# A change to a kernel

A Trainium2 kernel in Tile for eight cores. Each change is traced through the code before it is run; then its result is given, and at the end why.

## The inputs

From the reference program:

~~~python
kernel_name = 'mk_seq_preln_d1_jaxref_r8_e00280'
~~~

The reference program's inputs, by name, type and shape, before any split over the cores:

~~~text
L0_attn_x: bfloat16 [4, 1024, 128]
L0_attn_w_qkv: bfloat16 [128, 384]
L0_attn_b_qkv: bfloat16 [384]
L0_attn_w_out: bfloat16 [128, 128]
L0_attn_b_out: bfloat16 [128]
L0_attn_w1_rpe: bfloat16 [1, 32]
L0_attn_b1_rpe: bfloat16 [32]
L0_attn_w2_rpe: bfloat16 [32, 16]
L0_attn_b2_rpe: bfloat16 [16]
L0_ffn_router_w: bfloat16 [8, 128]
L0_ffn_w_gate: bfloat16 [8, 128, 256]
L0_ffn_w_up: bfloat16 [8, 128, 256]
L0_ffn_w_down: bfloat16 [8, 256, 128]
~~~

## The kernel

This version passes the check below. Parts that the changes do not touch are left out, as marked.

~~~python
import contextlib
import numpy as np
import concourse.bass as bass
from concourse import mybir
F32 = mybir.dt.float32
BF16 = mybir.dt.bfloat16
U32 = mybir.dt.uint32
ACT = mybir.ActivationFunctionType
ALU = mybir.AluOpType
ET = mybir.EngineType
H = 16
COPY01 = ()
ON_POOL01 = ()
ON_POOL23 = ()
KEPT = 4
LMAX = float(np.log1p(1023.0))
POOL_UNITS = (16, 26, 29, 33, 35, 48, 50, 52, 54, 56)
POOL_AV = (19, 29, 33, 36, 38, 52, 54, 56, 58, 60)
TR = 896
NW = 640
def input_shard_spec():
    return {}
def _bf16(a):
    import ml_dtypes
    return np.asarray(a, np.float32).astype(ml_dtypes.bfloat16)
def _consts(nc):
    def grp(off):
        r = np.concatenate([np.arange(NW) + off, np.arange(NW) + 512 + off]).astype(np.float32)
        rel = (np.sign(r) * np.log1p(np.abs(r))).astype(np.float32)
        return np.repeat(rel.reshape(2, 1, NW), 32, axis=1).reshape(64, NW)
    r = np.arange(2048, dtype=np.float32) - 1023
    rels = (np.sign(r) * np.log1p(np.abs(r))).astype(np.float32).reshape(1, 2048)
# ... lines 33 to 36 left out
    pack = np.concatenate(
        [np.eye(128, dtype=np.float32), hm, np.tile(np.arange(8, dtype=np.float32), (128, 1))], axis=1
    )
    z = np.zeros((128, 128))
    return (
        nc.inline_tensor(np.ascontiguousarray(relc), name="relc"),
        nc.inline_tensor(np.ascontiguousarray(pack), name="cpack"),
# ... lines 44 to 47 left out
def _rep(ap, n):
    return bass.AP(ap.tensor, ap.offset, [[0, n]] + [list(d) for d in ap.ap])
def kernel(tc, ins, outs):
    nc = tc.nc
# ... lines 52 to 55 left out
    fr_d = nc.dram_tensor("fr", [16, 2048], F32)
    eg_d = [nc.dram_tensor("eg0", [32, NW], BF16), nc.dram_tensor("eg1", [32, NW], BF16)]
    with contextlib.ExitStack() as es:
        cst = es.enter_context(tc.tile_pool(name="cst", bufs=1))
        wk = es.enter_context(tc.tile_pool(name="wk", bufs=3))
        pp = es.enter_context(tc.tile_pool(name="pp", bufs=16))
        pq = es.enter_context(tc.tile_pool(name="pq", bufs=4))
        ps = es.enter_context(tc.tile_pool(name="ps", bufs=3, space=bass.MemoryType.PSUM))
        pm = es.enter_context(tc.tile_pool(name="pm", bufs=1, space=bass.MemoryType.PSUM))
        po = es.enter_context(tc.tile_pool(name="po", bufs=1, space=bass.MemoryType.PSUM))
        mano = es.enter_context(contextlib.ExitStack())
        mano.enter_context(tc.manual_schedule(engines={ET.DVE, ET.Pool, ET.SP}))
        def psS(dtype=F32):
            return ps.tile([128, 1024 if dtype == F32 else 2048], dtype, tag="S", name="S")
        def psM(dtype=F32):
            return pm.tile([128, 512 if dtype == F32 else 1024], dtype, tag="M", name="M")
        def ct(shape, dtype, name):
            return cst.tile(shape, dtype, name=name)
# ... lines 74 to 82 left out
        def load_x(row, n0, n1):
            nc.sync.dma_start(
                out=xt[:, n0:n1, :],
                in_=xf[bass.ds(row, 128 * (n1 - n0)), :].rearrange("(n p) c -> p n c", p=128),
            )
# ... lines 88 to 140 left out
        def rpe_weights():
            for c in range(4):
                s = slice(32 * c, 32 * c + 32)
                nc.vector.tensor_copy(out=w2b[s, c % 2, :], in_=w2c[s, :])
            nc.vector.tensor_copy(out=b2f[:], in_=b2c[:])
            nc.gpsimd.tensor_copy(out=w2h[:], in_=w2b[:])
# ... lines 147 to 149 left out
        def bias_hid(reg, rel):
            s = slice(64 * reg, 64 * reg + 64)
            nc.scalar.activation(out=hid[s, :], in_=rel, func=ACT.Relu, scale=w1f[s, :], bias=b1f[s, :])
        def bias_hid1():
            s = slice(64, 128)
            nc.gpsimd.tensor_scalar(
                out=hid[s, :], in0=relt[s, :], scalar1=w1f[s, :], scalar2=b1f[s, :], op0=ALU.mult, op1=ALU.add
            )
            nc.gpsimd.tensor_scalar(out=hid[s, :], in0=hid[s, :], scalar1=0.0, scalar2=None, op0=ALU.max)
        def bias_mm0(f, a, b):
            for c in range(a, b):
                nc.tensor.matmul(
                    out=f[0:32, 128 * c : 128 * c + 128],
                    lhsT=w2b[0:64].rearrange("p a b -> p (a b)"),
                    rhs=hid[0:64, 128 * c : 128 * c + 128],
                    start=True,
                    stop=True,
                )
        hhi = ct([128, NW], BF16, "hhi")
        hlo = ct([128, NW], BF16, "hlo")
        def bias_split():
            s = slice(64, 128)
            nc.gpsimd.tensor_copy(out=hhi[s, :], in_=hid[s, :])
            nc.gpsimd.tensor_tensor(out=hlo[s, :], in0=hid[s, :], in1=hhi[s, :], op=ALU.subtract)
        def bias_mm_split(a, b):
            s = slice(64, 128)
            f = psM()
            for i, hh in enumerate((hhi, hlo)):
                nc.tensor.matmul(
                    out=f[0:32, 0 : b - a],
                    lhsT=w2h[s].rearrange("p a b -> p (a b)"),
                    rhs=hh[s, a:b],
                    start=(i == 0),
                    stop=(i == 1),
                )
            return f
        def bias_exp(reg, f, a=0, b=NW):
            nc.scalar.activation(out=egs[reg][:, a:b], in_=f[0:32, 0 : b - a], func=ACT.Exp, bias=b2f[:])
        def bias_out(reg):
            (nc.sync, nc.scalar)[reg].dma_start(out=eg_d[reg][:, :], in_=egs[reg][:])
        def table(reg, c0, c1, h0=0, h1=H):
            g = c0 // 512
            src = eg_d[reg][16 * g + h0 : 16 * g + h1, c0 - 512 * g : c1 - 512 * g]
            src = bass.AP(src.tensor, src.offset, [[1, 128]] + [list(d) for d in src.ap])
            nc.sync.dma_start(out=tab[reg][:, h0:h1, c0:c1], in_=src)
# ... lines 195 to 200 left out
        def ln_st(a, b):
            for n in range(a, b):
                nc.vector.bn_stats(out=st[:, n, :], in_=xt[:, n, :])
        def ln_mv(a, b):
            for n in range(a, b):
                nc.vector.bn_aggr(out=mv[:, n, :], in_=st[:, n, :])
        def ln_bn(a, b):
            ln_st(a, b)
            ln_mv(a, b)
        def ln_rstd(a, b):
            nc.vector.tensor_scalar(
                out=ve[:, a:b], in0=mv[:, a:b, 1], scalar1=1e-5, scalar2=None, op0=ALU.add
            )
            nc.gpsimd.tensor_tensor(out=rstd[:, a:b], in0=ve[:, a:b], in1=nhalf[:, a:b], op=ALU.pow)
        def ln_apply(a, b, eng=None):
            for n in range(a, b):
                (eng or nc.vector).tensor_scalar(
                    out=xn[:, n, :],
                    in0=xt[:, n, :],
                    scalar1=mv[:, n, 0:1],
                    scalar2=rstd[:, n : n + 1],
                    op0=ALU.subtract,
                    op1=ALU.mult,
                )
        def ln_transpose(a, b):
            tp = psM(BF16)
            for n in range(a, b):
                nc.tensor.transpose(out=tp[:, 128 * (n - a) : 128 * (n - a) + 128], in_=xn[:, n, :], identity=identj)
            return tp
        KT = ct([128, 1024], BF16, "KT")
        qT = ct([128, 512], BF16, "qT")
# ... lines 232 to 234 left out
        def mm_k(ps_, a, b):
            nc.tensor.matmul(out=ps_, lhsT=wqkv[:, 128:256], rhs=xnT[:, 128 * a : 128 * b], start=True, stop=True)
        def mm_q(ps_, a, b):
            nc.tensor.matmul(out=ps_, lhsT=wqkv[:, 0:128], rhs=xnT[:, 128 * a : 128 * b], start=True, stop=True)
        def mm_v(ps_, a, b):
            for n in range(a, b):
                nc.tensor.matmul(
                    out=ps_[:, 128 * (n - a) : 128 * (n - a) + 128],
                    lhsT=xnT[:, 128 * n : 128 * n + 128],
                    rhs=wqkv[:, 256:384],
                    start=True,
                    stop=True,
                )
        def ev_q(ps_, a, b):
            n = b - a
            if a:
                nc.vector.tensor_scalar(
                    out=qT[:, 128 * a : 128 * b].rearrange("p (n c) -> p n c", n=n),
                    in0=ps_.rearrange("p (n c) -> p n c", n=n)[:, :, ::-1],
                    scalar1=bf[:],
                    scalar2=None,
                    op0=ALU.add,
                )
                return
            nc.scalar.activation(
                out=qT[:, 128 * a : 128 * b].rearrange("p (n c) -> p n c", n=n),
# ... lines 261 to 264 left out
        def ev_v(ps_, a, b):
            nc.vector.tensor_copy(
                out=vaug[:, a:b, :, 0:8].rearrange("p n h d -> p (n h) d"),
                in_=ps_.rearrange("p (m d) -> p m d", d=8),
            )
        def heads_mask(o):
            h = slice(8 * o, 8 * o + 8)
            src = hcol[:, h].rearrange("p (h c) -> p h c", c=1).to_broadcast([128, 8, 128])
            nc.scalar.copy(out=hm01[:, h, :], in_=src)
        def q_mask(o, qt, eng=None):
            h = slice(8 * o, 8 * o + 8)
            q = qT[:, 128 * qt : 128 * qt + 128].rearrange("p (o c) -> p o c", o=1)
            (eng or nc.vector).tensor_tensor(
                out=qexp[:, h, qt, :], in0=q.to_broadcast([128, 8, 128]), in1=hm01[:, h, :], op=ALU.mult
            )
        O_tiles = {}
        gens, head01, gsb = [], [], []
        pend_mul, pend_av, pend_pool = [], [], []
        def kb_of(kp_, k):
            return (3, 7)[kp_ // 2] - 2 * (kp_ % 2) - k
        def unit_qk(qt, kp_, k, o):
            S = psS()
            kb = kb_of(kp_, k)
            for i in range(2):
                nc.tensor.matmul(
                    out=S[:, 512 * i : 512 * i + 512],
                    lhsT=KT[:, 128 * kb : 128 * kb + 128],
                    rhs=qexp[:, 8 * o + 4 * i : 8 * o + 4 * i + 4, qt, :],
                    start=True,
                    stop=True,
                )
            return S
        def unit_exp(qt, kp_, k, o, S):
            P = pp.tile([128, 8, 128], BF16, tag="P", name="P")
            nc.scalar.activation(out=P[:], in_=S[:], func=ACT.Exp, scale=float(1.0 / np.sqrt(8.0)))
            pend_mul.append(((qt, kp_, k, o), P))
        def do_mul(pool=False):
            key, P = pend_mul.pop(-1 if pool else 0)
            qt, kp_, k, o = key
            c0 = 128 * (qt + 2 * (kp_ % 2) + k)
            (nc.gpsimd if pool else nc.vector).tensor_tensor(
                out=P[:], in0=P[:], in1=tab[kp_ // 2][:, 8 * o : 8 * o + 8, c0 : c0 + 128], op=ALU.mult
            )
            (pend_pool if pool else pend_av).append((key, P))
        av_count = {}
        def do_av(pend=None):
            (qt, kp_, k, o), P2 = (pend or pend_av).pop(0)
            if qt not in O_tiles:
                O_tiles[qt] = po.tile([128, H, 9], F32, tag="O", name="O")
                av_count[qt] = 0
            O = O_tiles[qt]
# ... lines 316 to 326 left out
            if av_count[qt] == 16:
                norm(O_tiles.pop(qt), onp[:, qt, :].rearrange("p (h d) -> p h d", h=H))
                if qt % 2:
                    gens.append(head(qt - 1, onp[:, qt - 1 : qt + 1, :], xtb[:, qt - 1 : qt + 1, :], qt == 3))
                    if qt == 1:
                        head01.append(gens[-1])
        onp = ct([128, 4, 128], BF16, "onp")
        x2s = ct([128, 4, 128], F32, "x2s")
        x2h = ct([128, 4, 2, 128], BF16, "x2h")
        xTb = ct([128, 4, 128], BF16, "xTb")
        xg = ct([128, 8, 4, 128], BF16, "xg")
        def norm(O, on):
            rec = wk.tile([128, H], F32, name="rec")
            nc.vector.reciprocal(out=rec[:], in_=O[:, :, 8])
            nc.vector.tensor_tensor(
                out=on,
                in0=O[:, :, 0:8],
                in1=rec[:].rearrange("p (h o) -> p h o", o=1).to_broadcast([128, H, 8]),
                op=ALU.mult,
            )
        def head(q, on, xres, last):
            cp = nc.scalar.copy if last else nc.vector.tensor_copy
            two = lambda ap: ap.rearrange("p (n c) -> p n c", n=2)
            t1 = psM(BF16)
# ... lines 351 to 353 left out
            onT = wk.tile([128, 256], BF16, name="onT")
# ... lines 355 to 362 left out
            st2 = wk.tile([128, 2, 6], F32, name="st2")
            mv2 = wk.tile([128, 2, 2], F32, name="mv2")
# ... lines 365 to 367 left out
            rs2 = wk.tile([128, 2], F32, name="rs2")
            ve2 = wk.tile([128, 2], F32, name="ve2")
            nc.vector.tensor_scalar(out=ve2[:], in0=mv2[:, :, 1], scalar1=1e-5, scalar2=None, op0=ALU.add)
            nc.gpsimd.tensor_tensor(out=rs2[:], in0=ve2[:], in1=nhalf[:, 0:2], op=ALU.pow)
            yield
            xn2 = wk.tile([128, 2, 128], F32, name="xn2")
# ... lines 374 to 385 left out
            xTf = wk.tile([128, 256], F32, name="xTf")
            cp(out=xTf[:], in_=t2[:, 0:256])
            nc.gpsimd.tensor_copy(out=xTb[:, q : q + 2, :], in_=two(xTf[:]))
            lp = psM()
            for j in range(2):
# ... lines 391 to 394 left out
            lg = wk.tile([128, 16], F32, name="lg")
            nc.vector.tensor_copy(out=lg[:], in_=lp[:, 0:16])
            mx = wk.tile([128, 2, 8], F32, name="mx")
            ix = wk.tile([128, 2, 8], U32, name="ix")
# ... lines 399 to 401 left out
            ex = wk.tile([128, 2, 2], F32, name="ex")
            nc.gpsimd.tensor_tensor(out=ex[:], in0=inve[:], in1=mx[:, :, 0:2], op=ALU.pow)
            ixf = wk.tile([128, 2, 2], F32, name="ixf")
            nc.vector.tensor_copy(out=ixf[:], in_=ix[:, :, 0:2])
            e0 = wk.tile([128, 2, 2, 8], F32, name="e0")
# ... lines 407 to 413 left out
            sg = wk.tile([128, 2, 2], F32, name="sg")
            sm = wk.tile([128, 2, 1], F32, name="sm")
            nc.vector.tensor_scalar(out=sg[:], in0=ex[:], scalar1=1.0, scalar2=None, op0=ALU.add)
            nc.vector.reciprocal(out=sg[:], in_=sg[:])
            nc.vector.scalar_tensor_tensor(
                out=sm[:], in0=sg[:, :, 0:1], scalar=1e-10, in1=sg[:, :, 1:2], op0=ALU.add, op1=ALU.add
            )
            nc.vector.reciprocal(out=sm[:], in_=sm[:])
            nc.vector.tensor_tensor(out=sg[:], in0=sg[:], in1=sm[:].to_broadcast([128, 2, 2]), op=ALU.mult)
            nc.vector.tensor_tensor(
                out=e0[:].rearrange("p n k e -> p (n k) e"),
                in0=e0[:].rearrange("p n k e -> p (n k) e"),
                in1=sg[:].rearrange("p n (k o) -> p (n k) o", o=1).to_broadcast([128, 4, 8]),
                op=ALU.mult,
            )
            ge = wk.tile([128, 2, 8], BF16, name="ge")
            nc.vector.tensor_tensor(out=ge[:], in0=e0[:, :, 0, :], in1=e0[:, :, 1, :], op=ALU.add)
            if last:
                yield 1
            def gates(gb, half_, j):
                for i in range(4):
                    nc.tensor.matmul(
                        out=gb[:, 128 * i : 128 * i + 128],
                        lhsT=ge[:, j, 4 * half_ + i : 4 * half_ + i + 1].to_broadcast([128, 128]),
                        rhs=identb,
                        start=True,
                        stop=True,
                    )
            def gated(gb, half_, j, via=False):
                if via:
                    gs = wk.tile([128, 512], BF16, name="gsb")
                    nc.scalar.copy(out=gs[:], in_=gb[:, 0:512])
                    gb = gs
                nc.vector.tensor_tensor(
                    out=xg[:, 4 * half_ : 4 * half_ + 4, q + j, :],
                    in0=gb[:, 0:512].rearrange("p (e t) -> p e t", e=4),
                    in1=xTb[:, q + j : q + j + 1, :].to_broadcast([128, 4, 128]),
                    op=ALU.mult,
                )
            def residual():
                nc.gpsimd.tensor_copy(out=x2h[:, q : q + 2, 0, :], in_=x2s[:, q : q + 2, :])
                nc.gpsimd.tensor_tensor(
                    out=x2h[:, q : q + 2, 1, :],
                    in0=x2s[:, q : q + 2, :],
                    in1=x2h[:, q : q + 2, 0, :],
                    op=ALU.subtract,
                )
            if last:
                residual()
                yield 2
                def pair_gates(gb, i):
                    for c in range(4):
                        e, j = 2 * i + c // 2, c % 2
                        nc.tensor.matmul(
                            out=gb[:, 128 * c : 128 * c + 128],
                            lhsT=ge[:, j, e : e + 1].to_broadcast([128, 128]),
                            rhs=identb,
                            start=True,
                            stop=True,
                        )
                s_ = psS()
                for i, gb in enumerate((psM()[:], s_[:, 0:512], s_[:, 512:1024], None)):
                    gb = psM()[:] if gb is None else gb
                    pair_gates(gb, i)
                    gs = pq.tile([128, 512], BF16, tag="uc", name="gsb")
                    nc.scalar.copy(out=gs[:], in_=gb)
                    gsb.append(gs)
                return
            for half_ in range(2):
                for j in range(2):
                    gb = psM()
                    gates(gb, half_, j)
                    yield
                    gated(gb, half_, j)
            residual()
        def pairs(ap, b):
            return ap.rearrange("p (m b) -> p b m", b=2)[:, b, :]
        u01 = ct([128, KEPT, 512], BF16, "u01")
        def up(out, q, e):
            for k in range(2):
                nc.tensor.matmul(
                    out=out[:, 256 * k : 256 * k + 256],
                    lhsT=wu[:, e, 128 * k : 128 * k + 128],
                    rhs=xg[:, e, q : q + 2, :].rearrange("p n t -> p (n t)"),
                    start=True,
                    stop=True,
                )
        def ups(q=0):
            for e in range(KEPT):
                ub = psM()
                up(ub, q, e)
                yield
                nc.vector.tensor_copy(out=u01[:, e, :], in_=ub[:])
        def silus(q, i):
            g = psS()
            for jj in range(4):
                nc.tensor.matmul(
                    out=g[:, 256 * jj : 256 * jj + 256],
                    lhsT=wg[:, 2 * i + jj // 2, 128 * (jj % 2) : 128 * (jj % 2) + 128],
                    rhs=xTb[:, q : q + 2, :].rearrange("p n t -> p (n t)"),
                    start=True,
                    stop=True,
                )
            th = pp.tile([128, 2, 512], BF16, tag="P", name="th")
            nc.scalar.activation(out=th[:].rearrange("p a b -> p (a b)"), in_=g[:], func=ACT.Silu)
            return th
        def ups23(ths, copies):
            for i in range(4):
                ths.append(silus(2, i))
                ub = psS()
                for c in range(2):
                    e = 2 * i + c
                    u = ub[:, 512 * c : 512 * c + 512]
                    for k in range(2):
                        nc.tensor.matmul(
                            out=u[:, 256 * k : 256 * k + 256],
                            lhsT=wu[:, e, 128 * k : 128 * k + 128],
                            rhs=xTb[:, 2:4, :].rearrange("p n t -> p (n t)"),
                            start=True,
                            stop=True,
                        )
                for c in range(2):
                    u = ub[:, 512 * c : 512 * c + 512]
                    e = 2 * i + c
                    if e in copies:
                        uc = pq.tile([128, 512], BF16, tag="uc", name="uc")
                        nc.scalar.copy(out=uc[:], in_=u)
                        u = uc[:]
                    eng = nc.gpsimd if e in ON_POOL23 else nc.vector
                    eng.tensor_tensor(out=ths[i][:, c, :], in0=ths[i][:, c, :], in1=u, op=ALU.mult)
        def ffn(q, Y, yout, ths, gates=None):
            cnt = [0]
            def acc(lhs, rhs, last):
                for b in range(2):
                    nc.tensor.matmul(
                        out=Y[:, 128 * b : 128 * b + 128],
                        lhsT=pairs(lhs, b),
                        rhs=rhs,
                        start=(cnt[0] == 0),
                        stop=last,
                        skip_group_check=True,
                    )
                    cnt[0] += 1
            for j in range(2):
                for hl in range(2):
                    acc(identbj[:, (384, 256)[j] : (384, 256)[j] + 256], x2h[:, q + j, hl, :], False)
            ubs = {}
            slot = [None]
            def ahead(n):
                for e in range(KEPT, 8):
                    if e in ubs or len(ubs) >= n:
                        continue
                    i = len(ubs)
                    if i % 2 == 0:
                        slot[0] = psS()
                    ubs[e] = slot[0][:, 512 * (i % 2) : 512 * (i % 2) + 512]
                    up(ubs[e], q, e)
            hTs = []
            for e in range(8):
                hT = pq.tile([128, 512], BF16, tag="hT", name="hT")
                if gates:
                    nc.vector.tensor_tensor(
                        out=hT[:].rearrange("p (k t) -> p k t", k=2),
                        in0=ths[e // 2][:, e % 2, :].rearrange("p (k t) -> p k t", k=2),
                        in1=gates[e // 2][:, 256 * (e % 2) : 256 * (e % 2) + 256]
                        .rearrange("p (o t) -> p o t", o=1)
                        .to_broadcast([128, 2, 256]),
                        op=ALU.mult,
                    )
                else:
                    ahead(len([i for i in ubs if i < e]) + 4)
                    u = ubs[e] if e in ubs else u01[:, e, :]
                    if e in COPY01:
                        uc = pq.tile([128, 512], BF16, tag="uc", name="uc")
                        nc.scalar.copy(out=uc[:], in_=u)
                        u = uc[:]
                    eng = nc.gpsimd if e in ON_POOL01 else nc.vector
                    eng.tensor_tensor(out=hT[:], in0=ths[e // 2][:, e % 2, :], in1=u, op=ALU.mult)
                hTs.append(hT)
                for i in ([e - 1] if e else []) + ([7] if e == 7 else []):
                    for k in range(2):
                        acc(hTs[i][:, 256 * k : 256 * k + 256], wd[:, i, k, :], i == 7 and k == 1)
            if gates is None:
                nc.vector.tensor_copy(out=yout, in_=Y[:, 0:256])
            else:
                nc.scalar.copy(out=yout[:, 0:128], in_=Y[:, 0:128])
                nc.vector.tensor_copy(out=yout[:, 128:256], in_=Y[:, 128:256])
        flag = ct([1, 1], U32, "flag")
        safe = ct([128, 4], F32, "safe")
        def guard():
            G = psM()
            for i in range(2):
                nc.gpsimd.tensor_copy(out=gmask[:, 16 * i : 16 * i + 16], in_=hmask)
            for i in range(2):
                w = wqkv[:, 128 * i : 128 * i + 128]
                nc.tensor.matmul(out=G[:, 128 * i : 128 * i + 128], lhsT=w, rhs=w, start=True, stop=True)
            hx = wk.tile([32, 2], F32, name="hx")
            aw2 = wk.tile([32, 16], F32, name="aw2")
            b2a = wk.tile([16, 1], F32, name="b2a")
            one = wk.tile([128, 1], F32, name="one")
            ba = wk.tile([128, 1], F32, name="ba")
            g_ = nc.gpsimd
            g_.memset(safe[:], 1.0)
            g_.memset(one[:], 1.0)
            def absv(out, in_):
                nc.vector.scalar_tensor_tensor(out=out, in0=in_, scalar=-1.0, in1=in_, op0=ALU.mult, op1=ALU.max)
            absv(hx[:, 0:1], w1f[0:32])
            absv(aw2[:], w2b[0:32, 0, :])
            absv(b2a[:], b2f[0:16])
            absv(ba[:], bf[:])
            g_.tensor_scalar(out=hx[:, 0:1], in0=hx[:, 0:1], scalar1=LMAX, scalar2=b1f[0:32], op0=ALU.mult, op1=ALU.add)
            g_.tensor_scalar(out=hx[:, 0:1], in0=hx[:, 0:1], scalar1=0.0, scalar2=None, op0=ALU.max)
            g_.tensor_scalar(out=safe[:, 3:4], in0=ba[:], scalar1=0.5, scalar2=None, op0=ALU.is_le)
            yield
            ga = wk.tile([128, 2, 128], F32, name="ga")
            nc.vector.tensor_tensor(
                out=ga[:].rearrange("p i (h d) -> p (i h) d", d=8),
                in0=G[:, 0:256].rearrange("p (m d) -> p m d", d=8),
                in1=gmask[:].rearrange("p (m o) -> p m o", o=1).to_broadcast([128, 32, 8]),
                op=ALU.mult,
            )
            yield
            gs = wk.tile([128, 2], F32, name="gs")
            nc.vector.tensor_reduce(
                out=gs[:], in_=ga[:], op=ALU.add, axis=mybir.AxisListType.X, apply_absolute_value=True
            )
            g_.tensor_scalar(out=safe[:, 0:2], in0=gs[:], scalar1=float(0.9 / np.sqrt(8.0)), scalar2=None, op0=ALU.is_le)
            F = psM()
            nc.tensor.matmul(out=F[0:16, 0:1], lhsT=aw2[:], rhs=hx[:, 0:1], start=True, stop=True)
            yield
            nc.vector.tensor_scalar(
                out=safe[0:16, 2:3], in0=F[0:16, 0:1], scalar1=b2a[:], scalar2=24.0, op0=ALU.add, op1=ALU.is_le
            )
            C = psM()
            nc.tensor.matmul(out=C[0:1, 0:4], lhsT=one[:], rhs=safe[:], start=True, stop=True)
            yield
            low = wk.tile([1, 4], F32, name="low")
            nc.vector.tensor_scalar(out=low[:], in0=C[0:1, 0:4], scalar1=127.5, scalar2=None, op0=ALU.is_lt)
            nc.vector.tensor_reduce(out=flag[:], in_=low[:], op=ALU.max, axis=mybir.AxisListType.X)
            yield
        def shifted():
            space = [(t[:].rearrange("p h c -> p (h c)")) for t in tab]
            used = [0, 0]
            def ct(shape, dtype, name):
                n = int(np.prod(shape[1:])) * (2 if dtype == F32 else 1)
                i = 0 if used[0] + n <= H * TR else 1
                ap = space[i][0 : shape[0], used[i] : used[i] + n]
                used[i] += n
                ap = ap.bitcast(F32) if dtype == F32 else ap
                return ap if len(shape) == 2 else ap.rearrange("p (a b) -> p a b", a=shape[1])
            relr = ct([32, 2048], F32, "relr")
            fr = ct([16, 2048], F32, "fr_s")
            nc.sync.dma_start(out=relr[:], in_=_rep(rels_d[0, :], 32))
            nc.scalar.activation(out=relr[:], in_=relr[:], func=ACT.Relu, scale=w1f[0:32, :], bias=b1f[0:32, :])
            for i in range(4):
                f = psM()
                c = slice(512 * i, 512 * i + 512)
                nc.tensor.matmul(out=f[0:16, :], lhsT=w2b[0:32, 0, :], rhs=relr[:, c], start=True, stop=True)
                nc.vector.tensor_scalar(out=fr[:, c], in0=f[0:16, :], scalar1=b2f[0:16], scalar2=None, op0=ALU.add)
            nc.sync.dma_start(out=fr_d[:, :], in_=fr[:])
            wf = ct([128, 384], F32, "wf")
# ... lines 675 to 682 left out
            mx = wk.tile([128, 8], F32, name="mxs")
            nmx = wk.tile([128, 1], F32, name="nmx")
            rc = wk.tile([128, 1], F32, name="rc")
# ... lines 686 to 690 left out
            with tc.For_i(0, 4, 1) as b:
# ... lines 692 to 706 left out
                for i in range(2):
                    qk = psS()
                    for c in range(2):
                        nc.tensor.matmul(
# ... lines 711 to 716 left out
                    if i == 0:
                        nc.scalar.activation(out=qf[:], in_=qk[:][:, ::-1], func=ACT.Identity, bias=bf[:])
                    else:
                        nc.scalar.copy(out=kr[:], in_=qk[:])
                for n in range(8):
# ... lines 722 to 724 left out
                    )
                    ev_v(vp[:, 0:128], n, n + 1)
                for h in range(H):
                    src = fr_d[h : h + 1, :]
                    nc.sync.dma_start(out=tabh[:], in_=bass.AP(src.tensor, src.offset, [[1, 128], [1, 1920]]))
                    with tc.For_i(0, 8, 1) as qt:
                        nc.vector.tensor_scalar(
                            out=qh[:],
                            in0=qf[:, bass.ds(qt * 128, 128)],
                            scalar1=hmask[:, h : h + 1],
                            scalar2=None,
                            op0=ALU.mult,
                        )
                        S = psS()
                        for c in range(2):
                            c_ = slice(512 * c, 512 * c + 512)
                            nc.tensor.matmul(out=S[:, c_], lhsT=qh[:], rhs=kr[:, c_], start=True, stop=True)
                        nc.vector.tensor_tensor(
                            out=sb[:], in0=S[:], in1=tabh[:, bass.ds(qt * 128, 1024)], op=ALU.add
                        )
                        nc.vector.max(out=mx[:], in_=sb[:])
                        nc.vector.tensor_scalar(out=nmx[:], in0=mx[:, 0:1], scalar1=-1.0, scalar2=None, op0=ALU.mult)
                        nc.scalar.activation(out=pb[:], in_=sb[:], func=ACT.Exp, bias=nmx[:])
                        tp = psM(BF16)
                        for n in range(8):
                            c_ = slice(128 * n, 128 * n + 128)
                            nc.tensor.transpose(out=tp[:, c_], in_=pb[:, c_], identity=identb)
                        nc.vector.tensor_copy(out=pT[:], in_=tp[:])
                        O = po.tile([128, 16], F32, tag="O", name="Os")
                        for n in range(8):
                            nc.tensor.matmul(
                                out=O[:, 0:9],
                                lhsT=pT[:, 128 * n : 128 * n + 128],
                                rhs=vaug[:, n, h, :],
                                start=(n == 0),
                                stop=(n == 7),
                            )
                        nc.vector.reciprocal(out=rc[:], in_=O[:, 8:9])
                        nc.vector.tensor_scalar(
                            out=onall[:, bass.ds(qt, 1), 8 * h : 8 * h + 8].rearrange("p a d -> p (a d)"),
                            in0=O[:, 0:8],
                            scalar1=rc[:],
                            scalar2=None,
                            op0=ALU.mult,
                        )
                with tc.For_i(0, 2, 1) as g:
                    row = b * 1024 + g * 512
                    nc.sync.dma_start(
                        out=xres[:], in_=xf[bass.ds(row, 512), :].rearrange("(n p) c -> p n c", p=128)
                    )
                    nc.vector.tensor_copy(out=ong[:], in_=onall[:, bass.ds(g * 4, 4), :])
                    with_bias(xtb, xres)
                    for q in (0, 2):
                        for _ in head(q, ong[:, q : q + 2, :], xtb[:, q : q + 2, :], False):
                            pass
                    for q, y in ((0, y01), (2, y23)):
                        Y = po.tile([128, 256], F32, tag="O", name="Y")
                        for _ in ups(q):
                            pass
                        ffn(q, Y, y[:], [silus(q, i) for i in range(4)])
                        o1 = out.rearrange("b t c -> (b t) c")
                        nc.sync.dma_start(
                            out=o1[bass.ds(row + 128 * q, 256), :].rearrange("(t k) c -> t (k c)", k=2), in_=y[:]
                        )
        with tc.manual_schedule(engines={ET.PE, ET.Activation}):
            f0 = psS()
            for _ in range(10):
                nc.tensor.matmul(
                    out=f0[:, 0:512],
                    lhsT=vaug[:, 0:2].rearrange("p n h d -> p (n h d)")[:, 0:128],
                    rhs=vaug[:, 0:4].rearrange("p n h d -> p (n h d)")[:, 0:512],
                    start=True,
                    stop=True,
                )
            nc.vector.tensor_copy(out=w1f[:], in_=w1c[:])
            ln_bn(0, 2)
            ln_rstd(0, 2)
            nc.vector.tensor_copy(out=b1f[:], in_=b1c[:])
            heads_mask(0)
            bias_hid(0, relo[:])
            heads_mask(1)
            rpe_weights()
            ln_apply(0, 2)
            tpa = ln_transpose(0, 2)
            nc.vector.tensor_copy(out=xnT[:, 0:256], in_=tpa[:, 0:256])
            nc.gpsimd.tensor_copy(out=bf[:], in_=bqk[:, 0:1])
            ln_bn(2, 4)
            ln_rstd(2, 4)
            qa = psM()
            kv = po.tile([128, 512], F32, tag="O", name="kv")
            mm_q(qa[:, 0:128], 0, 1)
            ev_q(qa[:, 0:128], 0, 1)
            mm_k(kv[:, 0:256], 0, 2)
            mm_v(kv[:, 256:512], 0, 2)
            nc.scalar.copy(out=KT[:, 0:256], in_=kv[:, 0:256])
            bias_mm0(f0, 0, 2)
            q_mask(0, 0)
            q_mask(1, 0)
            bias_hid1()
            bias_split()
        u_order = [(0, 1, 1, 0), (0, 1, 1, 1), (0, 1, 0, 0), (0, 1, 0, 1)]
        u_order += [(0, 0, k, o) for k in (1, 0) for o in range(2)]
        for qt in range(4):
            for kp_ in range(4):
                for o in range(2):
                    for k in (0, 1):
                        if (qt, kp_, k, o) not in u_order:
                            u_order.append((qt, kp_, k, o))
        wg = ct([128, 8, 256], BF16, "wg")
        wu = ct([128, 8, 256], BF16, "wu")
        wd = ct([128, 8, 2, 128], BF16, "wd")
        brow = ct([1, 128], F32, "brow")
        brow2 = ct([1, 2, 128], BF16, "brow2")
        browb = ct([128, 128], F32, "browb")
        xtb = ct([128, 4, 128], F32, "xtb")
        def with_bias(out, in_):
            for n in range(4):
                nc.gpsimd.tensor_tensor(out=out[:, n, :], in0=in_[:, n, :], in1=browb[:], op=ALU.add)
        rwf = ct([128, 8], F32, "rwf")
        def prologue_rest():
            bias_mm0(f0, 2, 5)
            bias_exp(0, f0)
            bias_out(0)
            table(0, 256, 512, 0, 8)
            table(0, 256, 512, 8, 16)
            table(0, 0, 256, 0, 8)
            table(0, 0, 256, 8, 16)
            ln_apply(2, 4)
            tpb = ln_transpose(2, 4)
            ln_st(4, 8)
            nc.vector.tensor_copy(out=xnT[:, 256:512], in_=tpb[:, 0:256])
            ln_mv(4, 8)
            ln_rstd(4, 8)
            kb_ = psM()
            mm_k(kb_[:, 0:256], 2, 4)
            nc.vector.tensor_copy(out=KT[:, 256:512], in_=kb_[:, 0:256])
            yield
            ev_v(kv[:, 256:512], 0, 2)
            yield
            ln_apply(4, 8)
            yield
            tpc = ln_transpose(4, 8)
            nc.vector.tensor_copy(out=xnT[:, 512:1024], in_=tpc[:, 0:512])
            kc = psM()
            mm_k(kc[:], 4, 8)
            for c in (256, 0):
                nc.vector.tensor_copy(out=KT[:, 512 + c : 768 + c], in_=kc[:, c : c + 256])
            yield
            vb = psM()
            mm_v(vb[:, 0:256], 2, 4)
            ev_v(vb[:, 0:256], 2, 4)
            f1 = bias_mm_split(0, 512)
            bias_exp(1, f1, 0, 512)
            f2 = bias_mm_split(512, NW)
            bias_exp(1, f2, 512, NW)
            bias_out(1)
            yield
            vc = psM()
            mm_v(vc[:], 4, 8)
            ev_v(vc[:], 4, 8)
            table(1, 0, 256)
            table(1, 256, 512)
            for r in range(2):
                table(r, 512, 640)
            nc.sync.dma_start(out=identbj[:, 256:640], in_=identb_d[:, 256:640])
            nc.sync.dma_start(out=wg[:], in_=ins["L0_ffn_w_gate"].rearrange("e d h -> d e h"))
            nc.sync.dma_start(out=wu[:], in_=ins["L0_ffn_w_up"].rearrange("e d h -> d e h"))
            nc.sync.dma_start(out=wd[:], in_=ins["L0_ffn_w_down"].rearrange("e (k p) d -> p e k d", p=128))
            for r in range(2):
                table(r, 640, 768)
            for r in range(2):
                table(r, 768, 896)
            yield
            qb = psM()
            mm_q(qb[:, 0:384], 1, 4)
            ev_q(qb[:, 0:384], 1, 4)
            q_mask(0, 1, nc.gpsimd)
            q_mask(1, 1, nc.gpsimd)
            yield
            yield
            br = psM()
            nc.tensor.matmul(out=br[0:1, 0:128], lhsT=bqk[:, 2:3], rhs=wout[:], start=True, stop=False)
            nc.tensor.matmul(out=br[0:1, 0:128], lhsT=ones1[:, 0:1], rhs=bout[:], start=False, stop=True)
            nc.vector.tensor_copy(out=brow[:], in_=br[0:1, 0:128])
            nc.vector.tensor_copy(out=brow2[:, 0, :], in_=brow[:])
            nc.vector.tensor_tensor(out=brow2[:, 1, :], in0=brow[:], in1=brow2[:, 0, :], op=ALU.subtract)
            yield
            br = psM()
            for j in range(2):
                nc.tensor.matmul(out=br[:, 0:128], lhsT=ones1[:], rhs=brow2[:, j, :], start=(j == 0), stop=(j == 1))
            nc.vector.tensor_copy(out=browb[:], in_=br[:, 0:128])
            with_bias(xtb, xt[:, 0:4, :])
            nc.vector.tensor_copy(out=rwf[:], in_=rwb[:])
            yield
            yield from guard()
            q_mask(0, 2, nc.gpsimd)
            yield
            yield
            q_mask(1, 2, nc.vector)
            yield
            yield
            q_mask(0, 3, nc.gpsimd)
            yield
            yield
            q_mask(1, 3, nc.vector)
            yield
            yield
        y01 = ct([128, 256], BF16, "y01")
        y23 = ct([128, 256], BF16, "y23")
        def step():
            for g_ in list(gens):
                if next(g_, 1) == 1:
                    gens.remove(g_)
                    if g_ is head01[0]:
                        gens.append(ups())
        N = len(u_order)
        pro = prologue_rest()
        S_q = {m: unit_qk(*u_order[m]) for m in range(2)}
        acto = contextlib.ExitStack()
        for n in range(N):
            if n == 16:
                acto.enter_context(tc.manual_schedule(engines={ET.Activation}))
            next(pro, None)
            unit_exp(*u_order[n], S_q.pop(n))
            for m in (n + 1, n + 2):
                if m < N and m not in S_q and (m == n + 1 or n >= 0):
                    S_q[m] = unit_qk(*u_order[m])
            if n in POOL_UNITS:
                do_mul(True)
            if pend_pool and n in POOL_AV:
                do_av(pend_pool)
            if n >= 4:
                for i in range(2):
                    if len(pend_mul) > 1:
                        do_mul()
                        if len(pend_av) > 1:
                            do_av()
            step()
        while pend_mul:
            do_mul()
        while pend_av:
            do_av()
        acto.close()
        mano.close()
        last = gens.pop()
        e01 = ct([128, 8, 256], BF16, "e01")
        e23 = ct([128, 8, 256], BF16, "e23")
        op = out.rearrange("b t c -> (b t c)").rearrange("(r t c) -> t r c", r=8, c=256)
        Y = po.tile([128, 256], F32, tag="O", name="Y")
        while next(last) != 1:
            pass
        ffn(0, Y, y01[:], [silus(0, i) for i in range(4)])
        ths = []
        ups23(ths, (1, 4, 6))
        with tc.collective(replica_groups=[list(range(8))], shared_outs=[e01[:], e23[:]], sems=2) as cc:
            pat = "R p f -> S p R f"
            inc = cc.remote_dma_broadcast_einops(e01[:], y01[:], remote_sem=cc.sems[0], repeat=pat)
            Y3 = po.tile([128, 256], F32, tag="O", name="Y")
            while next(last) != 2:
                pass
            next(last, None)
            ffn(2, Y3, y23[:], ths, gsb)
            cc.wait_inc(cc.sems[0], inc, acquire=[e01[:]])
            nc.sync.dma_start(out=op[0:128], in_=e01[:])
            cc.remote_dma_broadcast_einops(e23[:], y23[:], remote_sem=cc.sems[1], repeat=pat)
            cc.wait_inc(cc.sems[1], inc, acquire=[e23[:]])
        nc.sync.dma_start(out=op[128:256], in_=e23[:])
        fv = nc.values_load(flag[0:1, 0:1], min_val=0, max_val=1)
        with tc.If(fv > 0):
            shifted()
~~~

## The check

Each version is built for the chip and then run in the instruction-level simulator with its race detector on. The run must end, and the outputs must be finite and agree with the reference within bounds. A version can fail by a data race, a semaphore race, a deadlock, NaN or inf, wrong values, a read of memory that it has not written, or a refusal by the build. The simulator fills memory that was never written with NaN and refuses most reads of bytes that still belong to an earlier tile. Tile gives a tile its slot at its first write; tiles of one tag take their slots in the order in which the code first writes them, while other ready work may be reordered; a deadlock over slots is found when the kernel is built.

## Change 1, to the kernel above

~~~diff
--- before.py
+++ after.py
@@ -541,6 +541,7 @@
                         u = uc[:]
                     eng = nc.gpsimd if e in ON_POOL23 else nc.vector
                     eng.tensor_tensor(out=ths[i][:, c, :], in0=ths[i][:, c, :], in1=u, op=ALU.mult)
+                    yield
         def ffn(q, Y, yout, ths, gates=None):
             cnt = [0]
             def acc(lhs, rhs, last):
@@ -590,6 +591,7 @@
                     eng = nc.gpsimd if e in ON_POOL01 else nc.vector
                     eng.tensor_tensor(out=hT[:], in0=ths[e // 2][:, e % 2, :], in1=u, op=ALU.mult)
                 hTs.append(hT)
+                yield
                 for i in ([e - 1] if e else []) + ([7] if e == 7 else []):
                     for k in range(2):
                         acc(hTs[i][:, 256 * k : 256 * k + 256], wd[:, i, k, :], i == 7 and k == 1)
@@ -781,7 +783,8 @@
                         Y = po.tile([128, 256], F32, tag="O", name="Y")
                         for _ in ups(q):
                             pass
-                        ffn(q, Y, y[:], [silus(q, i) for i in range(4)])
+                        for _ in ffn(q, Y, y[:], [silus(q, i) for i in range(4)]):
+                            pass
                         o1 = out.rearrange("b t c -> (b t) c")
                         nc.sync.dma_start(
                             out=o1[bass.ds(row + 128 * q, 256), :].rearrange("(t k) c -> t (k c)", k=2), in_=y[:]
@@ -821,7 +824,6 @@
             q_mask(0, 0)
             q_mask(1, 0)
             bias_hid1()
-            bias_split()
         u_order = [(0, 1, 1, 0), (0, 1, 1, 1), (0, 1, 0, 0), (0, 1, 0, 1)]
         u_order += [(0, 0, k, o) for k in (1, 0) for o in range(2)]
         for qt in range(4):
@@ -855,6 +857,7 @@
             nc.vector.tensor_copy(out=xnT[:, 256:512], in_=tpb[:, 0:256])
             ln_mv(4, 8)
             ln_rstd(4, 8)
+            bias_split()
             kb_ = psM()
             mm_k(kb_[:, 0:256], 2, 4)
             nc.vector.tensor_copy(out=KT[:, 256:512], in_=kb_[:, 0:256])
@@ -971,21 +974,42 @@
         e23 = ct([128, 8, 256], BF16, "e23")
         op = out.rearrange("b t c -> (b t c)").rearrange("(r t c) -> t r c", r=8, c=256)
         Y = po.tile([128, 256], F32, tag="O", name="Y")
-        while next(last) != 1:
-            pass
-        ffn(0, Y, y01[:], [silus(0, i) for i in range(4)])
+        def take(g, n=1):
+            for _ in range(n):
+                next(g, None)
+        tail = contextlib.ExitStack()
+        tail.enter_context(tc.manual_schedule(engines={ET.DVE}))
+        f01 = ffn(0, Y, y01[:], [silus(0, i) for i in range(4)])
         ths = []
-        ups23(ths, (1, 4, 6))
+        f23 = ups23(ths, (1, 4, 6))
+        take(f01, 2)
+        take(last, 1)
+        take(f01, 1)
+        take(last, 1)
+        take(f01, 2)
+        take(last, 1)
+        take(f01, 2)
+        take(last, 1)
+        take(f01, 1)
+        take(last, 1)
+        take(f01, 1)
+        take(f23, 1)
+        take(last, 1)
+        take(f01, 9)
         with tc.collective(replica_groups=[list(range(8))], shared_outs=[e01[:], e23[:]], sems=2) as cc:
             pat = "R p f -> S p R f"
             inc = cc.remote_dma_broadcast_einops(e01[:], y01[:], remote_sem=cc.sems[0], repeat=pat)
             Y3 = po.tile([128, 256], F32, tag="O", name="Y")
-            while next(last) != 2:
+            take(f23, 2)
+            while next(last, None) != 2:
                 pass
-            next(last, None)
-            ffn(2, Y3, y23[:], ths, gsb)
+            take(last)
+            o23 = ffn(2, Y3, y23[:], ths, gsb)
+            for g, n in (('a', 2), ('h', 2), ('a', 2), ('h', 2), ('a', 2), ('h', 5)):
+                take({"a": f23, "h": o23}[g], n)
             cc.wait_inc(cc.sems[0], inc, acquire=[e01[:]])
             nc.sync.dma_start(out=op[0:128], in_=e01[:])
+            tail.close()
             cc.remote_dma_broadcast_einops(e23[:], y23[:], remote_sem=cc.sems[1], repeat=pat)
             cc.wait_inc(cc.sems[1], inc, acquire=[e23[:]])
         nc.sync.dma_start(out=op[128:256], in_=e23[:])
~~~

### Trace

**Step 1. The hunks in order.**
- `ups23`: a `yield` after each (i, c) product, so it becomes a generator with 8 yields. Touches `ths`, psS tiles (tag "S", 3 slots) and pq tiles (tag "uc", 4 slots).
- `ffn`: a `yield` after `hTs.append(hT)`, 8 yields. Touches tag "hT", `Y`, psS.
- `shifted`: the `ffn` call is driven by a `for`.
- Prologue: `bias_split()` leaves the opening block and goes into `prologue_rest` after `ln_rstd(4, 8)`. Touches `hid`, `hhi`, `hlo` on Pool.
- Tail: `f01`, `f23`, `o23` and `last` are interleaved by `take`. DVE is placed under `tc.manual_schedule` until `tail.close()`.

Lines of `head` and `do_av` are left out. The hidden part of `head` may hold yields, so the exact stop of each `take(last, 1)` is not printed.

**Step 2. `bias_split` moved.** It reads `hid[64:128]`, which `bias_hid1()` writes on Pool before the move point. It writes `hhi` and `hlo`; their only reader is `bias_mm_split`, called two yields or more later through `f1 = bias_mm_split(0, 512)`. The writer still precedes the reader in program order, and `w2h` comes from `rpe_weights()` earlier. On Pool the neighbour before it is now the `rstd` pow of `ln_rstd(4, 8)`, which shares no bytes. The move closes on the order of `bias_split()` before `bias_mm_split`.

**Step 3. `shifted`.** Are the arguments evaluated differently? `[silus(q, i) for i in range(4)]` is evaluated when the generator is made, and the `for` exhausts it, including the final copy into `yout`. The instruction sequence is as before.

**Step 4. `f01` counted.** The takes before the collective are 2, 1, 2, 2, 1, 1 and finally 9. Trip 1 writes the residual `acc` products, runs `ahead(4)` and makes hT for e=0. Trip 8 makes hT for e=7. Trip 9 does the last `acc` calls and `nc.vector.tensor_copy(out=yout, in_=Y[:, 0:256])`, then ends. The sum 2+1+2+2+1+1 is 9, so `f01` ends before the first `f23` take, and the 9 later takes do nothing because of `next(g, None)`. `y01` is written before the broadcast reads it. Tag "hT" has 4 slots; hT(e) is read by matmuls traced one trip later, so no more than two are pending in program order. This closes.

**Step 5. PSUM "S" in the tail.** The `f01` silu tiles g are each freed by the Silu. `ahead` then takes two tiles, for e=4,5 and e=6,7, freed by the DVE products in trips 5 to 8, which precede every `f23` product. No cycle there. `Y3` shares tag "O" with `Y`; its first write in `o23` follows the `y01` copy that reads `Y`. This closes too.

**Step 6. `last` counted.** Six `take(last, 1)` calls come before the collective, five of them before `f23` starts. `f23` reads `xTb[:, 2:4, :]`, which `last` writes at `nc.gpsimd.tensor_copy(out=xTb[:, q : q + 2, :], ...)`. Does that come within five takes? The printed lines show one yield before it; the others would lie in the omitted lines. Likewise `while next(last, None) != 2` ends only if `yield 2` was not already consumed. Neither can be settled from print, and the verdict should not rest on them.

**Step 7. `f23` against `o23`.** `f23` yields after e=0,1,...,7. Its takes are:
- 1 before the collective: e=0.
- 2 inside it: e=1, e=2.
- first 'a': e=3, e=4.
- second 'a': e=5, e=6.
- third 'a': e=7, and the end.

`o23` takes are e=0,1; then e=2,3; then e=4 to 7 and the end. Data readiness: `o23` e=0 to 3 read `ths[0]` and `ths[1]`, finished by the f23 product for e=3; e=4 to 7 come after f23's e=7. The values are ready in order.

**Step 8. Tag "uc", the slots.** `pq` has `bufs=4`. Two places write this tag: `uc = pq.tile([128, 512], BF16, tag="uc", name="uc")` for e in (1, 4, 6), and `gs = pq.tile([128, 512], BF16, tag="uc", name="gsb")` four times in `last`. Does the interleaving still fit four slots? First writes in code order:
- U1: uc for e=1, in `take(f23, 2)`. Read by the DVE product for e=1, then free.
- G0, G1, G2, G3: the `gsb` tiles, written in `take(last)` after `yield 2`. U1's slot serves one of them, so all four slots are now held by gates.
- U2: uc for e=4, written in the first ('a', 2).
- U3: uc for e=6, in the second ('a', 2).

In the old code the whole `ups23` was traced first, so all three uc tiles preceded the gates and their readers came before the gates' first writes.

**Step 9. Who frees a slot for U2?** A gate is read only in `ffn` by `in1=gates[e // 2][...]`, on `nc.vector`. G0 is read by `o23` e=0 and e=1, G1 by e=2,3, G2 by e=4,5, G3 by e=6,7. The earliest release is G0's, after the DVE product of `o23` e=1.

That product belongs to ('h', 2), traced after the first ('a', 2). The first ('a', 2) contains the DVE product for f23 e=4, `eng.tensor_tensor(out=ths[i][:, c, :], ..., in1=u, ...)`, with `ON_POOL23 = ()`, so the engine is DVE, and `u = uc[:]` is U2.

**Step 10. Can DVE go round this?** `tail.enter_context(tc.manual_schedule(engines={ET.DVE}))` is entered before all of this and closed after the last `take`, so DVE keeps the written order here. The chain is:
- DVE f23 e=4 needs the ScalarE copy into U2.
- That copy is U2's first write and needs a "uc" slot.
- The slot needs G0's release, hence DVE `o23` e=0 and e=1.
- Those stand behind DVE f23 e=4 in the fixed DVE order.

Every link is a printed line, and the loop closes. The gates cannot yield their place to U2 either, since tiles of one tag are first written in code order and G0 to G3 come before U2. Free ordering on ScalarE and TensorE does not help, because no other slot of the tag exists. U1's release is already spent on the gates: five tiles precede U2, and only U1 among them is freed earlier.

**Step 11. Weighing.** Steps 2 to 5 close. Step 6 stays open but rests on unprinted yields; were the `while` to miss `yield 2`, that too would be a hang. The slot cycle of steps 8 to 10 does not depend on hidden lines or timing: seven "uc" tiles over four slots, with the sixth needed by a DVE instruction ahead of the ones that free the gates. It should surface while the kernel is built, before any simulated read. The forecast is a deadlock over the slots of tag "uc".

Verdict before the run: it deadlocks (chance of passing: 4 in 100).

### Result

The version deadlocked.

~~~text
concourse.bass_interp.DeadlockException: Deadlock detected!
Tile uc_1642 (needed by I-1643, InstTensorCopy from kernel.py::540) is waiting for a slot of tag 'uc' (without tag= or offset=, a tile's tag is its name) of pool 'pq' (bufs=4); all of that tag's slots are held by gsb_1608, gsb_1614, gsb_1620, gsb_1627.
If the tiles on a line above must be live at the same time, raise bufs= for their tag or give some of them another tag.
Core 0, ins I-1644, InstTensorTensor from kernel.py::543 deadlocked waiting for instruction I-1643, InstTensorCopy from kernel.py::540 to complete in instruction I-1644
Core 0, ins I-1654, InstTensorTensor from kernel.py::576 deadlocked waiting for instruction I-1644, InstTensorTensor from kernel.py::543 to start in instruction I-1654
Core 0, ins I-1656, InstTensorTensor from kernel.py::576 deadlocked waiting for instruction I-1654, InstTensorTensor from kernel.py::576 to start in instruction I-1656
Core 0, ins I-1657, InstTensorTensor from kernel.py::543 deadlocked waiting for instruction I-1643, InstTensorCopy from kernel.py::540 to complete in instruction I-1657
Core 0, ins I-1657, InstTensorTensor from kernel.py::543 deadlocked waiting for instruction I-1656, InstTensorTensor from kernel.py::576 to start in instruction I-1657
Core 0, ins I-1671, InstTensorCopy from kernel.py::540 deadlocked waiting for instruction I-1643, InstTensorCopy from kernel.py::540 to start in instruction I-1671
Core 0, ins I-1672, InstTensorTensor from kernel.py::543 deadlocked waiting for instruction I-1657, InstTensorTensor from kernel.py::543 to start in instruction I-1672
Core 0, ins I-1673, InstMatmult from kernel.py::549 deadlocked waiting for instruction I-1654, InstTensorTensor from kernel.py::576 to complete in instruction I-1673
Core 0, ins I-1674, InstMatmult from kernels/tile_own_d06e43b34b
~~~

## Trying a fix

Steps 8 to 10 found it: uc_1642 is U2, whose copy I-1643 feeds product I-1644; the four gsb holders are G0 to G3, and I-1654, which reads G0, waits behind I-1644. U2 and U3 need slots outside the gates' tag; "hT" has short-lived tiles of equal size.

~~~diff
--- before.py
+++ after.py
@@ -537,5 +537,5 @@
                     e = 2 * i + c
                     if e in copies:
-                        uc = pq.tile([128, 512], BF16, tag="uc", name="uc")
+                        uc = pq.tile([128, 512], BF16, tag="hT", name="uc")
                         nc.scalar.copy(out=uc[:], in_=u)
                         u = uc[:]
~~~

The gates keep four "uc" slots for four tiles. Tag "hT" now takes U2, hT0, hT1, U3: four tiles in four slots, and hT2 can reuse U2's slot once I-1644 has run. The matmuls that free hT tiles wait for no copy. SBUF does not grow. The risk is a hidden fault, chiefly whether `xTb[:, 2:4, :]` is written before the first `f23` take, which rests on left-out yields. Chance of passing: 86 in 100.

The patched version passed the check.

The run confirms that separating the tiles ends the deadlock; no chip ran it. The patch cures the fault and keeps the interleaving, but copies and `hT` tiles share four slots. "U2 and U3 need slots" overstates: with U2 alone moved, U3 could follow G0. "wait for no copy" is false: hT0's matmuls need I-1654, behind I-1644, which needs U2's copy. The patch moves U1 to "hT" too; the count of four leaves it out, and its product stands ahead of U2's. By the same count, `bufs=5` on `pq` should also serve, using more SBUF; it was not run.

## Why change 1 failed

The deciding rule, that one tag's tiles share `bufs` slots and are first written in code order, is the builder's; the message shows it at work.

The passing kernel had the same shared tag. There `ups23(ths, (1, 4, 6))` was traced whole before the gates, and no manual order held DVE after `mano.close()`.

On a chip. The build stops while the instructions are being ordered, so no program exists and nothing reaches a chip.

The trace in hindsight. Steps 8 to 10 decided it. Step 2 calls `bias_mm_split` the only reader of `hhi` and `hlo`, but `bias_split` itself reads `hhi` to make `hlo`; the order it argues for still holds. Step 4 has hT(e) read by matmuls traced one trip later, which is also false. hT(e) is made in trip e+1 and, except for e=7, read in trip e+3. No more than two are pending even so, and step 4's conclusion stands.

Step 6 rested on omitted `head` lines. The gsb tiles exist in the message, so the `while` did meet `yield 2`; its possible hang did not happen. The other doubt, `xTb` after five takes, is answered by the patched version: it keeps those takes, and its outputs are finite and agree with the reference. The PSUM slots of step 5 held in that run too.

To carry over. When a change reorders code that shares a pool tag, list the tag's first writes in the new code order and check that no slot's last reader waits, through data, slots or a fixed engine order, for the instruction that needs the slot.
